# A change to a kernel

A Trainium2 kernel in raw Bass. Each change is traced through the code before it is run; then its result is given, and at the end why.

## The kernel

This version passes the check below. Parts that the changes do not touch are left out, as marked.

~~~python
from contextlib import ExitStack
import concourse.bass as bass
from concourse import mybir
# ... lines 4 to 9 stand in the diff
ACT = mybir.ActivationFunctionType
AX = mybir.AxisListType
MULT, ADD, SUB = ALU.mult, ALU.add, ALU.subtract
P = 128
LN_EPS = 1e-5
RMS_EPS = 1e-6
RSQRT_MAGIC = 0x5F3759DF
RSQRT_STEPS = 10
RMS_EVENTS = 1 + RSQRT_STEPS
HD = 16
GH = 4
HW = 2 * HD
LEAD = 15
PLACE = (0, 1, 3, 2)
TILE = (0, 1, 3, 2)
VALUE_AT = (0, 2, 5)
HEADS_AT = (1, 3, 6, 4)
PROJECTION_TILE = (0, 0, 1, 1, 3, 2, 2)
SRC_SLOTS = (-7, 0, 8, 13)
WEIGHT_SLOTS = (-7, 0, 1, 1, 12, 13)
RMS_SLOTS = (16, 20, 27)
RMS_TILES = (slice(0, 2), slice(3, 4), slice(2, 3))
RMS_OF = (0, 0, 2, 1)
# ... lines 33 to 38 stand in the diff
ROUTE_START = (120, 240)
ROUTER_SLOT = 112
ROUTE_TURN = (18, 26, 42, 50)
ROUTE_NORMAL = (4, 5, 28, 29)
ROUTE_LOGITS, ROUTE_BACK, ROUTE_RANK = 66, 90, 98
ROUTE_GATED = (94, 95, 100, 101)
ROUTE_RELOAD = 124
FIRST_LOAD_SLOT = 343
FIRST_SLOTS = (347, 348, 353, 354)
FIRST_LOW_SLOTS = (348, 349, 356, 357)
FIRST_PRODUCT_SLOTS = (351, 355)
FIRST_COPY_SLOTS = (361, 362)
SECOND_PRODUCT_SLOTS = (365, 369, 373, 377)
NEXT_PRODUCT_SLOT = 386
# ... lines 53 to 61 left out
TR = 112
# ... lines 63 to 67 left out
        self.engine, self.seen = engine, {}
    def wait_ge(self, sem, value):
        if value > self.seen.get(sem.name, 0):
            self.engine.wait_ge(sem, value)
            self.seen[sem.name] = value
# ... lines 73 to 92 left out
def lay_out(k, nc, stack):
    def sem(name):
        return stack.enter_context(nc.semaphore(name))
    def sb(name, shape, dt, scope=stack):
        return scope.enter_context(nc.sbuf_tensor(name, shape, dt))
    k.bank = [stack.enter_context(nc.psum_tensor(f"bank{i}", [P, 512], F32)) for i in range(4)]
    k.score_banks = stack.enter_context(nc.psum_tensor("score_banks", [P, 4, 512], F32))
    k.bank += [k.score_banks[:, i, :] for i in range(4)]
    N, B, D, KD, H = k.N, k.B, k.D, k.KD, k.H
    k.ident32 = sb("ident32", [P, P], F32)
    k.gates = sb("gates", [P, 2], F32)
    k.x_all = sb("x_all", [P, B, D], F32)
    k.ln_raw = sb("ln_raw", [N, B, 6], F32)
    k.ln_mv = sb("ln_mv", [N, B, 2], F32)
    k.ln_var = sb("ln_var", [N, B], F32)
    k.ln_rstd = sb("ln_rstd", [N, B], F32)
    k.ln_tmp = sb("ln_tmp", [N, B], F32)
# ... lines 110 to 112 left out
    k.w_first = [[sb(f"w_first_{n}_{p}", [P, KD, P], F32R) for p in ("hi", "lo")] for n in ("gate", "up")]
# ... lines 114 to 122 left out
    with scope:
        def buf(name, shape, dt):
            return sb(name, shape, dt, scope)
        k.wqT = [carve_r(P, [KD, D], F32R) for _ in range(2)]
        k.wkvT = [carve_r(P, [KD, 2, D], F32R) for _ in range(2)]
        k.ctx_raw = [carve(P, [KD, k.M], F32) for _ in range(2)]
        k.srcT = [[carve_r(P, [KD, P], F32R) for _ in range(2)] for _ in range(2)]
        k.xn = carve(N, [D], F32)
        k.square = carve(P, [D], F32)
        k.k_raw = carve(P, [k.NMT, D], F32)
        k.q_raw = carve(N, [D], F32)
        k.sumsq = [buf(f"sumsq{i}", [P, k.NMT + 1, H], F32) for i in range(2)]
        k.rms = [buf(f"rms{i}", [P, k.NMT + 1, H], F32) for i in range(2)]
        k.rms_tmp = buf("rms_tmp", [P, k.NMT + 1, H], F32)
        k.k_pack = [buf(f"k_pack{t}", [P, H, HW], F16) for t in range(k.NMT)]
        k.q_pack = buf("q_pack", [k.NQ16, 2, H, HW], F16)
        k.kT = [buf(f"kT{i}", [P, H // GH, k.NMT * P], F16) for i in range(2)]
# ... lines 140 to 148 stand in the diff
    def late(name, shape, dt):
        return sb(name, shape, dt)
    k.logitsT = k.rows[0][0:k.E, 0:k.CW]
    k.none_fill = k.rows[0].bitcast(I32)[:, 0:k.E * k.CAP // P]
    k.w_raw = [carve(P, [PART], F32) for _ in range(2)]
    k.rows += [carve(P, [D], F32) for _ in range(2)]
    k.hidden = [carve(P, [max(k.width)], F32) for _ in range(2)]
    k.up_first = carve(P, [k.width[0]], F32)
    k.w_raw += [carve(P, [PART], F32), late("w_raw3", [P, PART], F32)]
    k.w_split = [[[carve_r(P, [PART], F32R) for _ in range(2)] for _ in range(3)]]
    k.xn_both = [xnT0, xnT1]
    k.xnT = [[t[:, x] for x in range(2)] for t in k.xn_both] + [[carve_r(P, [KD, k.width[2]], F32R) for _ in range(2)]]
    k.xnT += [[late(f"xnT_{p}{c}", [P, KD, k.width[c]], F32R)[:] for p in ("hi", "lo")] for c in range(3, NCH)]
    k.w_split += [[[carve_r(P, [PART], F32R) for _ in range(2)] for _ in range(2)] +
                  [[late(f"wdown1_{p}", [P, PART], F32R) for p in ("hi", "lo")]]]
    k.w_split += [[[late(f"w{n}2_{p}", [P, PART], F32R) for p in ("hi", "lo")] for n in ("gate", "up", "down")]]
# ... lines 165 to 167 left out
    k.y_rows = [k.x_all[:, k.tile0[-1] + i, :] for i in range(NT)]
    lay_out_semaphores(k, sem)
def lay_out_routing(k, sb):
    N, E = k.N, k.E
# ... lines 172 to 184 left out
    k.slot = sb("slot", [N, k.B], I32)
    k.token_id = sb("token_id", [N, k.B], I32)
    k.columns = sb("columns", [N, E], F32)
    k.list_base = sb("list_base", [N, E], F32)
    k.before = sb("before", [N, N], F16)
# ... lines 190 to 193 left out
def lay_out_semaphores(k, sem):
    k.x_in = [sem(f"x_in{i}") for i in range(len(X_PARTS))]
    k.ctx_in = [sem(f"ctx_in{i}") for i in ("_even", "_odd", "_rest")]
    k.weights_in = [sem(f"weights_in{i}") for i in range(4)]
    k.gates_in, k.router_in, k.lists_cleared, k.table_out, k.x2_out = (
        sem(n) for n in ("gates_in", "router_in", "lists_cleared", "table_out", "x2_out"))
    k.rows_out = [sem(f"rows_out{i}") for i in range(4)]
    k.x1_out, k.x1_back = ([sem(f"x1_{n}{c}") for c in range(k.NCH)] for n in ("out", "back"))
    k.gates_ready, k.ident32_made, k.constants_made = (
        sem(n) for n in ("gates_ready", "ident32_made", "constants_made"))
    k.w_high, k.w_low, k.rows_cleared = (sem(n) for n in ("w_high", "w_low", "rows_cleared"))
    k.ln_v, k.xn_made = (sem(n) for n in ("ln_v", "xn_made"))
    k.src_turned, k.src_high, k.src_low, k.projected = (
        sem(n) for n in ("src_turned", "src_high", "src_low", "projected"))
    k.v_copied, k.raw_copied, k.squared, k.summed = (
        sem(n) for n in ("v_copied", "raw_copied", "squared", "summed"))
# ... lines 210 to 218 stand in the diff
        sem(n) for n in ("rt_normal", "rt_turned", "rt_high", "rt_low", "rt_small"))
    k.logits_made, k.logits_copied, k.logits_turned, k.gate_tanh, k.ranked, k.xs_made = (
        sem(n) for n in ("logits_made", "logits_copied", "logits_turned", "gate_tanh", "ranked", "xs_made"))
    k.counts_made, k.sweeps_v = (sem(n) for n in ("counts_made", "sweeps_v"))
    k.first_high, k.first_low, k.first_copied, k.spill_moved = (
        sem(n) for n in ("first_high", "first_low", "first_copied", "spill_moved"))
    k.shared_down, k.x2_made, k.y_cleared = (sem(n) for n in ("shared_down", "x2_made", "y_cleared"))
    k.first = sweep_semaphores(sem, "first", it0=16, u0=4)
    k.again = sweep_semaphores(sem, "again", it0=0, u0=0)
class Sweep:
    pass
def sweep_semaphores(sem, name, it0, u0):
    r = Sweep()
    r.name, r.it0, r.u0 = name, it0, u0
    r.w_in = [sem(f"{name}_w_in{i}") for i in range(4)]
    r.w_high, r.w_low = sem(f"{name}_w_high"), sem(f"{name}_w_low")
    r.gu, r.silu, r.mult = sem(f"{name}_gu"), sem(f"{name}_silu"), sem(f"{name}_mult")
    r.h_high, r.h_low, r.routed_down = (sem(f"{name}_{n}") for n in ("h_high", "h_low", "routed_down"))
    r.gate_copied, r.gate_summed = sem(f"{name}_gate_copied"), sem(f"{name}_gate_summed")
    r.ids_in = sem(f"{name}_ids_in")
    r.rows_in = [sem(f"{name}_rows_in{i}") for i in range(4)]
    r.xt_turned, r.xt_high, r.xt_low = (sem(f"{name}_{n}") for n in ("xt_turned", "xt_high", "xt_low"))
    r.residual_in = [sem(f"{name}_residual_in{i}") for i in range(NT)]
    r.y_added = sem(f"{name}_y_added")
    r.y_out = [sem(f"{name}_y_out{i}") for i in range(NT)]
    return r
def preparing(k, s):
# ... lines 246 to 253 stand in the diff
    return 4 * u + (4 if b == k.B - 1 or (b, u) == (k.B - 2, 4) else PV_SLOT)
def route_offsets(s):
    return [(c, s - ROUTE_START[c]) for c in range(EARLY)]
def unit_at(k, s):
    return (s // 24, s % 24 // 12, s % 12 // 4) if 0 <= s < 24 * k.B and s % 4 == 0 else None
def turn_order(k):
    order = []
    for s in range(k.first_slot, k.last_slot):
# ... lines 262 to 268 stand in the diff
    return order, {name: n for n, name in enumerate(order)}
def projection_end(i):
    return (12 * i + 11) * 24 // 84
def taken_slot(i):
    return projection_end(i) + 1
def pe_attention(k):
    PE, w = k.PE, Waits(k.PE)
    for s in range(k.first_slot, k.last_slot):
        if unit_at(k, s + 1):
            pe_scores(k, PE, w, s + 1)
        for b, j in preparing(k, s):
            if j == SRC_SLOTS[2]:
                pe_turn_source(k, PE, w, b)
            for n in range(84):
                if n * 24 // 84 == j:
# ... lines 284 to 290 stand in the diff
                    pe_weighted_values(k, PE, w, b, u // 3, u % 3)
        for c, o in route_offsets(s):
            for j in range(CT):
                if o == ROUTE_TURN[j]:
                    pe_route_turn(k, PE, w, c, j)
            if o == ROUTE_LOGITS:
                pe_route_logits(k, PE, w, c)
            if o == ROUTE_BACK:
                pe_route_back(k, PE, w, c)
            if o == ROUTE_RANK:
                pe_route_rank(k, PE, w, c)
        for which in range(2):
            if s == FIRST_PRODUCT_SLOTS[which]:
                pe_gate_up(k, k.first, PE, w, 0, 0, 0, which, k.xnT[0], k.width[0])
        for n in range(4):
            if s == SECOND_PRODUCT_SLOTS[n]:
                pe_gate_up(k, k.first, PE, w, 0, 0, 1, n // 2, k.xnT[0], k.width[0], n % 2, 2)
        if s == NEXT_PRODUCT_SLOT:
            w.wait_ge(k.rt_low, k.parts_before[2 * CT])
            pe_gate_up(k, k.first, PE, w, 1, 0, 0, 0, k.xnT[1], k.width[1])
    return w
def wait_turn_bank(k, w, name):
    place = k.turn_place[name]
    if place:
        kind, *at = k.turn_names[place - 1]
# ... lines 316 to 322 stand in the diff
    w.wait_ge(k.ident32_made, 2)
    w.wait_ge(k.xn_made, b + 1)
    wait_turn_bank(k, w, ("src", b))
    bank = k.bank[0]
    for j in range(k.KD):
        turned = PE.transpose(bank[:, P * j:P * j + k.N], k.xn[:, P * j:P * j + P], k.ident32[0:k.N, 0:k.N])
    turned.then_inc(k.src_turned, 1)
def pe_project(k, PE, w, b, n):
    i, m = divmod(n, 12)
    t = PROJECTION_TILE[i]
    rows, j, (a, c) = k.rows_of(t), m // 3, PAIR[m % 3]
    place = 7 * b + i
    bank = k.bank[2 + (place + 1) % 2]
# ... lines 336 to 349 left out
def pe_scores(k, PE, w, s):
# ... lines 351 to 354 left out
    w.wait_ge(k.exped, n)
    for r in range(GH):
        block = GH * z + r
        for part in range(2):
            for j in range(GH):
                rows = slice(HW * j, HW * j + HW)
# ... lines 361 to 363 left out
    product.then_inc(k.scored, 1)
def pe_weighted_values(k, PE, w, b, z, t):
    n = 6 * b + 3 * z + t
    m = k.rows_of(t)
    w.wait_ge(k.outs_cleared, 1)
    w.wait_ge(k.v_copied, 3 * b + t + 1)
    w.wait_ge(k.exped, n + 1)
    w.wait_ge(k.outs_taken, 2 * b + z)
    for r in range(GH):
        for j in range(GH):
            product = PE.matmul(k.bank[1][HW * j:HW * j + HD + 1, k.N * r:k.N * r + k.N],
                                k.values[b % 2][0:m, t, 16 * z + GH * r + j, :], k.probs[n % 2][0:m, j, r, :],
                                start=(t == 0 and r == 0), stop=(t == k.NMT - 1 and r == GH - 1),
                                skip_group_check=True)
    product.then_inc(k.weighted, 1)
def pe_turn_outputs(k, PE, w, b, z):
    w.wait_ge(k.outs_taken, 2 * b + z + 1)
# ... lines 381 to 388 stand in the diff
        A.dma_start(k.gates[:, i:i + 1], g.rearrange("(a n) -> a n", a=1).to_broadcast([P, 1])).then_inc(k.gates_in, 16)
    for s in range(k.first_slot, k.last_slot):
        for n in (n for n, at in enumerate(WEIGHT_SLOTS) if prep_start(0) + at == s):
            act_weight_high(k, A, w, n)
        if s == prep_start(0) + 16:
            w.wait_ge(k.constants_made, k.n_constants)
        if unit_at(k, s):
            act_exp(k, A, w, s)
        for b, j in preparing(k, s):
            for p in range(4):
                if j == SRC_SLOTS[p] + 1:
                    act_source_high(k, A, w, b, TILE[p])
        if s == prep_start(0) + 16:
            w.wait_ge(k.gates_in, 32)
            A.activation(k.gates[:], k.gates[:], ACT.Tanh).then_inc(k.gates_ready, 1)
# ... lines 404 to 413 left out
        for b, i in scoring(k, s):
# ... lines 415 to 417 left out
        if s == ROUTER_SLOT:
            w.wait_ge(k.router_in, 16)
            A.activation(k.wrT[0][:], k.w_router_raw[:], ACT.Copy).then_inc(k.router_high, 1)
# ... lines 421 to 434 left out
def weight_views(k, n):
    kind, half = divmod(n, 2)
    j = slice(2 * half, 2 * half + 2)
    split = [t[:, j, :] for t in k.wqT] if kind == 2 else [t[:, j, 1 - kind, :] for t in k.wkvT]
    return k.w_stage[kind % 2][:, j, :], *split
def act_weight_high(k, A, w, n):
    src, high, _ = weight_views(k, n)
    w.wait_ge(k.weights_in[n % 4], 16 * (n // 4 + 1))
    A.activation(high, src, ACT.Copy).then_inc(k.w_high, 1)
def source_views(k, b, t):
    rows = k.rows_of(t)
    if t < k.NMT:
        src = k.ctx_raw[b % 2][:, :, P * t:P * t + rows]
    else:
        src = k.bank[0][:].rearrange("p (k r) -> p k r", k=k.KD)[:, :, 0:rows]
    return src, *(s[:, :, 0:rows] for s in k.srcT[PLACE[t] % 2])
def act_source_high(k, A, w, b, t):
    src, high, _ = source_views(k, b, t)
# ... lines 453 to 460 left out
    A.activation(high, src, ACT.Copy).then_inc(k.src_high, 1)
def projection_bank(k, b, i):
    return k.bank[2 + (7 * b + i + 1) % 2]
def act_take_heads(k, A, w, b, t):
# ... lines 465 to 471 left out
    A.activation(dst, psum, ACT.Copy).then_inc(k.raw_copied, 1)
    w.wait_ge(k.summed, n)
    A.activation(k.square[0:rows, :], psum, ACT.Square).then_inc(k.squared, 1)
def act_copy_values(k, A, w, b, t):
    m = k.rows_of(t)
    psum = projection_bank(k, b, VALUE_AT[t])[0:m, :].rearrange("p (h d) -> p h d", d=HD)
    w.wait_ge(k.projected, 7 * b + VALUE_AT[t] + 1)
    w.wait_ge(k.weighted, 6 * (b - 2) + 3 + t + 1)
    A.activation(k.values[b % 2][0:m, t, :, 0:HD], psum, ACT.Copy).then_inc(k.v_copied, 1)
def pack_views(k, t):
    if t < k.NMT:
        pack = k.k_pack[t]
        return k.rows_of(t), k.k_raw[:, t, :], pack[:].unsqueeze(2)[:, :, :, 0:HD], pack[:, :, HD:HW]
    pack = k.q_pack[0:k.N, 0].rearrange("p h (s d) -> p h s d", s=2)
    return k.N, k.q_raw, pack, k.q_pack[0:k.N, 1, :, 0:HD]
def normed_view(k, t):
    rows = k.rows_of(t)
    return (k.k_raw[0:rows, t, :] if t < k.NMT else k.q_raw[0:rows]).rearrange("p (h d) -> p h d", d=HD)
def act_pack_high(k, A, w, b, t):
    rows, _, high, _ = pack_views(k, t)
    w.wait_ge(k.scaled, 4 * b + PLACE[t] + 1)
    w.wait_ge(k.pack_turned[t], 16 * b)
    src = normed_view(k, t).unsqueeze(2)
    A.activation(high[0:rows], src if t < k.NMT else src.to_broadcast([rows, k.H, 2, HD]), ACT.Copy).then_inc(k.pack_high, 1)
def act_exp(k, A, w, s):
    n = s // 4
    w.wait_ge(k.scored, n + 1)
# ... lines 499 to 508 stand in the diff
    for s in range(k.first_slot, k.last_slot):
        for n in (n for n, at in enumerate(WEIGHT_SLOTS) if prep_start(0) + at == s):
            dve_weight_low(k, V, w, n)
        if s == prep_start(0) + 2:
            w.wait_ge(k.constants_made, 2)
            w.wait_ge(k.ident32_made, 2)
        if s == prep_start(0) + 16:
            w.wait_ge(k.constants_made, k.n_constants)
        for b, j in preparing(k, s):
            for p in range(4):
                if j == SRC_SLOTS[p] + 2:
                    dve_source_low(k, V, w, b, TILE[p])
        for c in range(len(X_PARTS)):
            if c >= 2:
                dve_layer_norm(k, V, w, 0, c, s - X_SLOTS[c])
            elif s == (k.first_slot, prep_start(0) + 7)[c]:
                for step in range(CT + 2):
# ... lines 526 to 532 stand in the diff
            for n in range(7):
                if j == taken_slot(n) + 1 and n not in VALUE_AT:
                    dve_sum_squares(k, V, w, b, PROJECTION_TILE[n])
            for t in range(4):
                if j == PACK_SLOTS[t]:
                    dve_scale(k, V, w, b, t)
                if j == PACK_LOW_SLOTS[t]:
                    dve_pack_low(k, V, w, b, t)
            for g in range(3):
                if j == RMS_SLOTS[g]:
                    dve_rms(k, V, w, b, g)
        for c in range(k.NCH - 1):
            dve_layer_norm(k, V, w, 1, c, s - 96 * (c + 1) - 22)
        if s == ROUTER_SLOT + 1:
# ... lines 547 to 573 left out
        for step in range(CT - 1):
# ... lines 575 to 579 left out
def rsqrt_step(engine, y, t, x, i):
    if i == 0:
        return engine.tensor_scalar(y.bitcast(I32), x.bitcast(I32), -0.5, float(RSQRT_MAGIC), MULT, ADD)
    if i % 3 == 1:
        return engine.scalar_tensor_tensor(out=t, in0=y, scalar=-0.5, in1=y, op0=MULT, op1=MULT)
    if i % 3 == 2:
        return engine.tensor_tensor(t, t, x, MULT)
    return engine.scalar_tensor_tensor(out=y, in0=t, scalar=1.5, in1=y, op0=ADD, op1=MULT)
def dve_weight_low(k, V, w, n):
    src, high, low = weight_views(k, n)
    w.wait_ge(k.w_high, n + 1)
    V.tensor_tensor(low, src, high.bitcast(F32), SUB).then_inc(k.w_low, 1)
def ln_part(x1, c):
    return (CT * c, CT * c + CT) if x1 else X_PARTS[c]
def ln_done(x1, c):
    done = 0
    for at in [(0, i) for i in range(len(X_PARTS))] + [(1, i) for i in range(4)]:
        first, end = ln_part(*at)
        done += 2 * (end - first) + 1 + RSQRT_STEPS
        if at == (x1, c):
            return done
def dve_layer_norm(k, V, w, x1, c, step):
    first, end = ln_part(x1, c)
    before = ln_done(x1, c) - 1 - RSQRT_STEPS
    if 0 <= step < end - first:
        if x1:
            w.wait_ge(k.x1_made, 2 * (first + step + 1))
        else:
            w.wait_ge(k.x_in[c], 16)
        V.bn_stats(k.ln_raw[:, first + step, :], k.x_all[0:k.N, first + step, :]).then_inc(k.ln_v, 1)
    part = slice(first, end)
    if step == CT:
# ... lines 612 to 615 left out
        V.tensor_scalar(k.ln_var[:, part], k.ln_mv[:, part, 1], LN_EPS, None, ADD).then_inc(k.ln_v, 1)
# ... lines 617 to 620 left out
def dve_source_low(k, V, w, b, t):
    src, high, low = source_views(k, b, t)
    w.wait_ge(k.src_high, 4 * b + PLACE[t] + 1)
    V.tensor_tensor(low, src, high.bitcast(F32), SUB).then_inc(k.src_low, 1)
def dve_normalise_x(k, V, w, b):
    w.wait_ge(k.ln_v, ln_done(0, [c for c, (first, end) in enumerate(X_PARTS) if first <= b < end][0]))
    w.wait_ge(k.src_turned, b)
    V.tensor_scalar(k.xn, k.x_all[0:k.N, b, :], k.ln_mv[:, b, 0:1], k.ln_rstd[:, b:b + 1], SUB, MULT).then_inc(k.xn_made, 1)
def dve_sum_squares(k, V, w, b, t):
# ... lines 630 to 633 left out
    V.tensor_reduce(k.sumsq[b % 2][0:rows, t, :], k.square[0:rows, :].rearrange("p (h d) -> p h d", d=HD),
                    AX.X, ADD).then_inc(k.summed, 1)
def dve_rms(k, V, w, b, g):
    tiles = RMS_TILES[g]
    s, root, tmp = (t[:, tiles, :] for t in (k.sumsq[b % 2], k.rms[b % 2], k.rms_tmp))
    before = RMS_EVENTS * (3 * b + g)
    w.wait_ge(k.summed, 4 * b + 2 + g)
    V.tensor_scalar(s, s, 1.0 / HD, RMS_EPS, MULT, ADD).then_inc(k.rms_v, 1)
    w.wait_ge(k.scaled, 4 * (b - 2) + 2 + g)
    for step in range(RSQRT_STEPS):
        w.wait_ge(k.rms_v, before + step + 1)
        rsqrt_step(V, root, tmp, s, step).then_inc(k.rms_v, 1)
def dve_scale(k, V, w, b, t):
    rows, src, _, _ = pack_views(k, t)
    n = 4 * b + PLACE[t]
    w.wait_ge(k.rms_v, RMS_EVENTS * (3 * b + RMS_OF[t] + 1))
    w.wait_ge(k.raw_copied, n + 1)
    V.tensor_tensor(normed_view(k, t), src[0:rows].rearrange("p (h d) -> p h d", d=HD),
                    k.rms[b % 2][0:rows, t, :].unsqueeze(2).to_broadcast([rows, k.H, HD]), MULT).then_inc(k.scaled, 1)
def dve_pack_low(k, V, w, b, t):
# ... lines 654 to 676 stand in the diff
    w.wait_ge(k.ident32_made, 1)
    G.affine_select(out=k.ident32[:], in_=k.ident32[:], compare_op=ALU.not_equal, fill=1.0, base=0,
                    pattern=[[-1, P]], channel_multiplier=1).then_inc(k.ident32_made, 1)
    for t in k.sumsq:
        G.memset(t[:], 1.0).then_inc(k.constants_made, 1)
# ... lines 682 to 691 stand in the diff
                    pool_store_gated(k, G, w, c, j)
            if o == ROUTE_RELOAD:
                pool_reload(k, G, w, c)
        if s == FIRST_LOAD_SLOT:
            w.wait_ge(k.src_low, 4 * k.B)
            w.wait_ge(k.src_turned, k.B)
            for t in k.rows[2:4]:
                G.memset(t[:], 0.0).then_inc(k.rows_cleared, 1)
    return w
def route_bank(k, c, i):
    return k.bank[0] if c < EARLY else k.bank[2 + route_place(c, i) % 2]
def route_place(c, i):
    return 2 + 7 * (c - EARLY) + i
# ... lines 705 to 726 left out
def token_parts(k, t0, t1):
    parts = []
    for c in range(k.NCH):
        first, end = max(t0, P * k.tile0[c]), min(t1, P * k.tile0[c] + k.width[c])
        if first < end:
            parts.append((c, slice(first - P * k.tile0[c], end - P * k.tile0[c]), slice(first - t0, end - t0)))
# ... lines 733 to 735 left out
def pe_route_turn(k, PE, w, c, j):
    w.wait_ge(k.rt_normal, CT * c + j + 1)
    wait_route_bank(k, w, c, j)
    bank, rows = route_bank(k, c, j), k.rows[row_buffer(k, c, j)]
    for i in range(k.KD):
        turned = PE.transpose(bank[:, P * i:P * i + k.N], rows[0:k.N, P * i:P * i + P], k.ident32[0:k.N, 0:k.N])
    turned.then_inc(k.rt_turned, 1)
def pe_route_logits(k, PE, w, c):
    bank = route_bank(k, c, CT)
# ... lines 745 to 753 left out
def pe_route_back(k, PE, w, c):
    bank = route_bank(k, c, CT + 1)
    w.wait_ge(k.logits_copied, c + 1)
    wait_route_bank(k, w, c, CT + 1)
    for i in range(CT):
        turned = PE.transpose(bank[0:k.N, k.E * i:k.E * i + k.E], k.logitsT[:, k.N * i:k.N * i + k.N],
                              k.ident32[0:k.E, 0:k.E])
    turned.then_inc(k.logits_turned, 1)
def pe_route_rank(k, PE, w, c):
    bank = route_bank(k, c, CT + 2)
    w.wait_ge(k.moe_constants, k.n_moe_constants)
# ... lines 765 to 782 left out
def act_route_high(k, A, w, c, j):
# ... lines 784 to 787 left out
    for chunk, columns, part in token_parts(k, t0, t0 + k.N):
        A.activation(turned_part(k, c, chunk, 0)[:, :, columns], turned_rows(k, route_bank(k, c, j), k.N)[:, :, part],
                     ACT.Copy).then_inc(k.rt_high, 1)
def act_route_logits(k, A, w, c):
    w.wait_ge(k.logits_made, c + 1)
    w.wait_ge(k.logits_turned, c)
    A.activation(k.logitsT, route_bank(k, c, CT)[0:k.E, 0:k.CW], ACT.Copy).then_inc(k.logits_copied, 1)
# ... lines 795 to 804 left out
def dve_route_normal(k, V, w, c, j):
# ... lines 806 to 812 left out
    V.tensor_scalar(k.rows[i][0:k.N, :], k.x_all[0:k.N, b, :], k.ln_mv[:, b, 0:1], k.ln_rstd[:, b:b + 1],
                    SUB, MULT).then_inc(k.rt_normal, 1)
# ... lines 815 to 822 left out
    before = ROUTE_V * c
# ... lines 824 to 829 left out
def dve_route_gate(k, V, w, c):
    b0, before = CT * c, ROUTE_V * c
# ... lines 832 to 835 left out
    V.tensor_scalar(k.gate[:], k.gate[:], 0.5, 0.5, MULT, ADD).then_inc(k.rt_small, 1)
# ... lines 837 to 839 left out
    V.tensor_tensor(k.gate_rstd[:], k.gate[:], k.ln_rstd[:, b0:b0 + CT], MULT).then_inc(k.rt_small, 1)
    w.wait_ge(k.rt_small, before + 11)
    w.wait_ge(k.moe_constants, k.n_moe_constants)
    V.tensor_tensor(k.onehot[:], k.columns[:].unsqueeze(1).to_broadcast([k.N, CT, k.E]),
                    k.expert[:].unsqueeze(2).to_broadcast([k.N, CT, k.E]), ALU.is_equal).then_inc(k.rt_small, 1)
def dve_route_gated(k, V, w, c, j):
# ... lines 846 to 850 left out
    V.tensor_scalar(k.rows[i][0:k.N, :], k.x_all[0:k.N, b, :], k.ln_mv[:, b, 0:1], k.gate_rstd[:, j:j + 1],
                    SUB, MULT).then_inc(k.xs_made, 1)
def dve_route_place(k, V, w, c):
    before = ROUTE_V * c
    w.wait_ge(k.rt_small, before + 13)
    V.tensor_reduce(k.chunk_count[:], k.onehot[:].rearrange("n j e -> n e j"), AX.X, ADD).then_inc(k.rt_small, 1)
    w.wait_ge(k.ranked, c + 1)
    V.tensor_tensor(k.place[:], route_bank(k, c, CT + 2)[0:k.N, 0:CT * k.E].rearrange("n (j e) -> n j e", j=CT),
                    k.list_base[:].unsqueeze(1).to_broadcast([k.N, CT, k.E]), ADD).then_inc(k.rt_small, 1)
    w.wait_ge(k.rt_small, before + 14)
    V.tensor_tensor(k.counted[:, (c + 1) % 2, :], k.chunk_count[:], k.counted[:, c % 2, :],
                    ADD).then_inc(k.rt_small, 1)
    w.wait_ge(k.rt_small, before + 15)
    V.tensor_tensor(k.place[:], k.place[:], k.onehot[:], MULT).then_inc(k.rt_small, 1)
def dve_route_slot(k, V, w, c):
    b0, before = CT * c, ROUTE_V * c
    w.wait_ge(k.rt_small, before + 17)
    V.tensor_reduce(k.slot_f[:], k.place[:], AX.X, ADD).then_inc(k.rt_small, 1)
# ... lines 869 to 894 left out
        G.indirect_dma_start(k.lists, bass.IndirectOffsetOnAxis(ap=k.slot[:, b:b + 1], axis=0),
                             k.token_id[:, b:b + 1], None).then_inc(k.table_out, 16)
# ... lines 897 to 904 left out
def chunk_rows(k, c):
    first, end = k.tile0[c], k.tile0[c + 1]
    whole = min(end, k.T // P)
    parts = [(P, slice(P * first, P * whole), slice(first, whole))]
    if whole < end:
        parts.append((k.T - P * whole, slice(P * whole, k.T), slice(whole, end)))
    return parts
def pool_reload(k, G, w, c):
    w.wait_ge(k.x1_out[c], 16)
    w.wait_ge(k.xs_made, k.tile0[c + 1])
    for rows, tokens, tiles in chunk_rows(k, c):
        G.dma_start(k.x_all[0:rows, tiles, :],
                    k.x1_rows[tokens, :].rearrange("(t p) d -> p t d", p=rows)).then_inc(k.x1_back[c], 16)
def pool_moe_constants(k, G, w):
    G.iota(k.token_id[:], [[k.N, k.B]], base=0, channel_multiplier=1).then_inc(k.moe_constants, 1)
# ... lines 920 to 928 left out
    G.affine_select(out=k.before[:], in_=k.ones16[:], compare_op=ALU.is_gt, fill=0.0, base=0,
                    pattern=[[1, k.N]], channel_multiplier=-1).then_inc(k.moe_constants, 1)
# ... lines 931 to 937 left out
def sp_load_weights(k, SP, w, kind, half):
    w.wait_ge(k.w_low, 2 * (kind - 1))
    j = slice(2 * half, 2 * half + 2)
    SP.dma_start(k.w_stage[kind % 2][:, j, :], (k.w_v, k.w_k, k.w_q)[kind][:, j, :]).then_inc(k.weights_in[2 * (kind % 2) + half], 16)
def sp_load_context(k, SP, w, b, tiles=slice(0, None)):
    if b >= 2:
        w.wait_ge(k.src_low, 4 * (b - 1))
    keys = slice(P * (tiles.start or 0), P * tiles.stop if tiles.stop else k.M)
    n = 2 if tiles.start else b % 2
    SP.dma_start(k.ctx_raw[b % 2][:, :, keys], k.ctxT[b][:, :, keys]).then_inc(k.ctx_in[n], 16)
def sp_load_x(k, SP, c):
    part = slice(*X_PARTS[c])
    SP.dma_start(k.x_all[0:k.N, part, :], k.x[part].rearrange("b n d -> n b d")).then_inc(k.x_in[c], 16)
def sp_store_x1(k, SP, w, c):
    w.wait_ge(k.x1_made, 2 * CT * (c + 1))
    SP.dma_start(k.x1_rows[k.CW * c:k.CW * c + k.CW, :].rearrange("(b n) d -> n b d", n=k.N),
                 k.x_all[0:k.N, CT * c:CT * c + CT, :]).then_inc(k.x1_out[c], 16)
def sp_turn_pack(k, SP, w, b, t):
    w.wait_ge(k.pack_low, 4 * b + PLACE[t] + 1)
    w.wait_ge(k.scored, 6 * (b - 1))
    if t < k.NMT:
        src, dst = k.k_pack[t][:].rearrange("p h c -> p (h c)"), k.kT[b % 2][:, :, P * t:P * t + P]
# ... lines 960 to 965 stand in the diff
    sp_load_weights(k, SP, w, 0, 0)
    sp_load_context(k, SP, w, 0, slice(0, 1))
    sp_load_weights(k, SP, w, 0, 1)
    for half in range(2):
        sp_load_weights(k, SP, w, 1, half)
    sp_load_context(k, SP, w, 0, slice(1, None))
    sp_load_x(k, SP, 1)
    for half in range(2):
        sp_load_weights(k, SP, w, 2, half)
    sp_load_context(k, SP, w, 1)
    SP.dma_start(k.w_router_raw[:], k.w_router).then_inc(k.router_in, 16)
    for c in range(2, len(X_PARTS)):
        sp_load_x(k, SP, c)
    for s in range(k.first_slot, k.last_slot):
        for b, j in preparing(k, s):
            for t in range(4):
                if j == PACK_LOW_SLOTS[t]:
# ... lines 983 to 988 stand in the diff
        if s == FIRST_LOAD_SLOT:
            w.wait_ge(k.src_low, 4 * k.B)
            for part in range(2):
                sp_load_part(k, k.first, SP, w, part)
    w.wait_ge(k.pack_low, 4 * k.B)
    sp_load_part(k, k.first, SP, w, 2)
    return w
def part_source(k, r, part):
    u, which = divmod(part, 3)
    if u < r.u0:
        gate_up, down, q = k.w_sh_gate_up, k.w_sh_down, u
    else:
        e, q = divmod(u - r.u0, k.NQ)
# ... lines 1002 to 1008 left out
def sp_load_part(k, r, SP, w, part):
    src = part_source(k, r, part)
    w.wait_ge(r.w_low, part - 3)
    SP.dma_start(k.w_raw[part % 4][:].rearrange("p (a c) -> p a c", a=src.shape[1]), src).then_inc(r.w_in[part % 4], 16)
# ... lines 1013 to 1019 left out
def first_views(k, n):
    j, which = divmod(n, 2)
    src, high, low = (t[:].rearrange("p (k f) -> p k f", k=k.KD)[:, :, P * j:P * j + P]
                      for t in (k.w_raw[which], *k.w_split[0][which]))
    return (src, *(t[:] for t in k.w_first[which])) if j == 0 else (src, high, low)
def act_first_high(k, A, w, n):
    src, high, _ = first_views(k, n)
    w.wait_ge(k.first.w_in[n % 2], 16)
    if n >= 2:
        w.wait_ge(k.projected, 7 * k.B)
    A.activation(high, src, ACT.Copy).then_inc(k.first_high if n < 2 else k.first.w_high, 1)
def dve_first_low(k, V, w, n):
    src, high, low = first_views(k, n)
    w.wait_ge(k.first_high if n < 2 else k.first.w_high, n % 2 + 1)
    V.tensor_tensor(low, src, high.bitcast(F32), SUB).then_inc(k.first_low if n < 2 else k.first.w_low, 1)
def dve_first_copy(k, V, w, which):
    w.wait_ge(k.first.gu, which + 1)
    w.wait_ge(k.pack_low, 4 * k.B)
    V.tensor_copy((k.hidden[0], k.up_first)[which][:, 0:k.width[0]],
                  k.bank[product_bank(k.first, 0, 0, which)][:, 0:k.width[0]]).then_inc(k.first_copied, 1)
def act_part_high(k, r, A, w, part):
# ... lines 1041 to 1044 left out
    A.activation(k.w_split[u % 3][which][0][:], k.w_raw[part % 4][:], ACT.Copy).then_inc(r.w_high, 1)
# ... lines 1046 to 1054 left out
def pe_gate_up(k, r, PE, w, it, u, j, which, xs, width, share=0, shares=1):
    bank = k.bank[product_bank(r, it, j, which)]
    weight = [t[:].rearrange("p (k f) -> p k f", k=k.KD)[:, :, P * j:P * j + P] for t in k.w_split[u % 3][which]]
    taken = (r.silu, r.mult)[which]
    if it < min(r.it0, CT) and j == 0:
        weight = [t[:] for t in k.w_first[which]]
        w.wait_ge(k.first_low, which + 1)
    else:
        w.wait_ge(r.w_low, 3 * u + which + 1)
    if r.it0 and it == 0:
        if j == 0:
            w.wait_ge((k.v_copied, k.squared)[which], (k.NMT, k.NMT + 1)[which] * k.B)
        else:
            w.wait_ge(k.first_copied, which + 1)
    elif r.it0 and it == 1:
# ... lines 1070 to 1076 stand in the diff
    for i in range(k.KD * share // shares, k.KD * (share + 1) // shares):
        for n, (a, x) in enumerate(PAIR):
            made = PE.matmul(bank[:, 0:width], weight[a][:, i, :], xs[x][:, i, 0:width],
                             start=(i == 0 and n == 0), stop=(i == k.KD - 1 and n == 2))
    if share == shares - 1:
        made.then_inc(r.gu, 1)
def pe_expert_gate(k, r, PE, w, n, j):
    it, u, xs = r.it0 + n, r.u0 + n, k.xn_both[n // k.NQ % 2]
    bank = k.bank[product_bank(r, it, j, 0)]
    high, low = (t[:].rearrange("p (k f) -> p k f", k=k.KD)[:, :, P * j:P * j + P] for t in k.w_split[u % 3][0])
    w.wait_ge(r.w_low, 3 * u + 1)
    if n:
        w.wait_ge(r.gate_summed, 2 * n + j - 1)
    else:
# ... lines 1091 to 1096 left out
def act_copy_gate(k, r, A, w, n, j):
# ... lines 1098 to 1100 left out
    A.activation(k.hidden[j][:, 0:SLOTS], k.bank[product_bank(r, it, j, 0)][:, SLOTS:2 * SLOTS],
                 ACT.Copy).then_inc(r.gate_copied, 1)
def dve_sum_gate(k, r, V, w, n, j):
    gate = k.hidden[j][:, 0:SLOTS]
    w.wait_ge(r.gate_copied, 2 * n + j + 1)
    V.tensor_tensor(gate, k.bank[product_bank(r, r.it0 + n, j, 0)][:, 0:SLOTS], gate, ADD).then_inc(r.gate_summed, 1)
# ... lines 1107 to 1118 left out
def act_h_high(k, r, A, w, it, j, width):
# ... lines 1120 to 1124 left out
    A.activation(k.hT[it % 2][0][:, j, 0:width], k.hidden[j][:, 0:width], ACT.Copy).then_inc(r.h_high, 1)
def dve_mult(k, r, V, w, it, j, width):
# ... lines 1127 to 1133 left out
    V.tensor_tensor(h, up[:, 0:width], h, MULT).then_inc(r.mult, 1)
# ... lines 1135 to 1196 left out
        for chunk, step in route_at(point + j):
            pe_route(k, PE, w, chunk, step)
def act_shared(k, A, w):
    r = k.first
    w.wait_ge(k.pack_low, 4 * k.B)
    for it in range(16):
        point = shared_points(it)
        for j in range(KF):
# ... lines 1205 to 1210 left out
            if (it, j) == (0, 0):
                act_silu(k, r, A, w, 0, 1, k.width[0])
                w.wait_ge(k.x1_made, 2 * k.B)
# ... lines 1214 to 1224 left out
def act_shared_out(k, A, w, it, point):
    q, c = divmod(it, 4)
    for j in range(CT):
        for chunk, step in route_at(point + j):
            act_route(k, A, w, chunk, step)
    if q == k.NQ - 1:
        w.wait_ge(k.x2_made, shared_downs(k, it + 1))
        for rows, tokens, tiles in chunk_rows(k, c):
            A.dma_start(k.x2_rows[tokens, :].rearrange("(t p) d -> p t d", p=rows),
                        k.x_all[0:rows, tiles, :]).then_inc(k.x2_out, 16)
def dve_shared(k, V, w):
    r = k.first
    w.wait_ge(k.x1_made, 2 * k.B)
    for it in range(16):
        point = shared_points(it)
        for j in range(KF):
            for p in (point, point + 1):
                for step, at in enumerate(LAST_NORM_POINTS):
                    if p == at:
# ... lines 1244 to 1261 left out
def dve_shared_add(k, V, w, it, point):
    q, c = divmod(it, 4)
    for j in range(4):
        t = k.tile0[c] + j
        for chunk, step in route_at(point + j):
            dve_route(k, V, w, chunk, step)
        if t < k.tile0[c + 1]:
# ... lines 1269 to 1274 left out
            V.scalar_tensor_tensor(out=k.x_all[0:rows, t, :], in0=k.bank[4 + j][0:rows, :],
                                   scalar=k.gates[0:rows, 1:2], in1=k.x_all[0:rows, t, :], op0=MULT,
                                   op1=ADD).then_inc(k.x2_made, 1)
def dve_count_sweeps(k, V, w):
# ... lines 1279 to 1283 left out
    V.tensor_reduce(k.sweeps_f[:, 1:2], k.sweep_edges[:], AX.X, ADD).then_inc(k.sweeps_v, 1)
    w.wait_ge(k.sweeps_v, 3)
    V.tensor_copy(k.sweeps[:], k.sweeps_f[:, 1:2]).then_inc(k.sweeps_v, 1)
def pool_shared(k, G, w):
    r = k.first
    w.wait_ge(k.projected, 7 * k.B)
    for x in range(2):
        G.tensor_copy(k.xnT[EARLY][x][:, :, 0:k.spilled], k.spill[x][:]).then_inc(k.spill_moved, 1)
    w.wait_ge(k.x1_made, 2 * k.B)
# ... lines 1293 to 1295 left out
        for chunk, step in route_at(point):
            pool_route(k, G, w, chunk, step)
    w.wait_ge(k.xs_made, k.B)
# ... lines 1299 to 1302 left out
def sp_shared(k, SP, w):
    w.wait_ge(k.x1_made, 2 * k.B)
    sp_store_x1(k, SP, w, k.NCH - 1)
    for part in range(3, n_parts(k, k.first)):
        sp_load_part(k, k.first, SP, w, part)
def turned_bank(e, i):
    return 2 + i if e == 0 else 4 + NT * (e % 2) + i
def pe_turn_rows(k, r, PE, w, e, i):
# ... lines 1311 to 1318 left out
    bank = k.bank[turned_bank(e, i)]
    for j in range(k.KD):
        turned = PE.transpose(bank[:, P * j:P * j + TR], k.rows[n % 4][0:TR, P * j:P * j + P], k.ident32[0:TR, 0:TR])
    turned.then_inc(r.xt_turned, 1)
def act_rows_high(k, r, A, w, e, i):
# ... lines 1324 to 1329 left out
    A.activation(k.xnT[e % 2][0][:, :, TR * i:TR * i + TR], turned_rows(k, k.bank[turned_bank(e, i)], TR),
                 ACT.Copy).then_inc(r.xt_high, 1)
# ... lines 1332 to 1335 left out
def act_load_ids(k, r, A, w, index):
    if r is k.first:
        w.wait_ge(k.table_out, 16 * k.B)
        sweep = slice(0, 1)
# ... lines 1340 to 1439 left out
def dve_add_residual(k, r, V, w, e):
    for i in range(NT):
        w.wait_ge(r.routed_down, NT * (4 * e + 3) + i + 1)
        w.wait_ge(r.residual_in[i], 16 * (e + 1))
        V.scalar_tensor_tensor(out=k.y_rows[i][0:TR, :], in0=k.bank[4 + NT * (e % 2) + i][0:TR, :],
                               scalar=k.gates[0:TR, 1:2], in1=k.y_rows[i][0:TR, :], op0=MULT, op1=ADD).then_inc(r.y_added, 1)
# ... lines 1446 to 1454 left out
        w.wait_ge(r.y_out[i], 16 * k.E)
def build_program(nc, x, ctxT, g_xattn, g_ffn, w_q, w_k, w_v, w_router, w_gate_up, w_down,
                  w_sh_gate_up, w_sh_down, out):
    k = Kernel()
    k.PE, k.A, k.V, k.G, k.SP = nc.tensor, nc.scalar, nc.vector, nc.gpsimd, nc.sync
    k.x, k.ctxT, k.g_xattn, k.g_ffn, k.w_q, k.w_k, k.w_v = x, ctxT, g_xattn, g_ffn, w_q, w_k, w_v
    k.w_router, k.w_gate_up, k.w_down = w_router, w_gate_up, w_down
    k.w_sh_gate_up, k.w_sh_down = w_sh_gate_up, w_sh_down
    k.B, k.N, k.D = x.shape
    k.M = ctxT.shape[3]
    k.KD, k.H = k.D // P, k.D // HD
    k.NMT = -(-k.M // P)
    k.NQ16 = -(-k.N // 16) * 16
# ... lines 1468 to 1474 stand in the diff
    k.tile0 = [tiles // k.NCH * c for c in range(k.NCH)] + [tiles]
    k.width = [min(k.T, P * k.tile0[c + 1]) - P * k.tile0[c] for c in range(k.NCH)]
    k.EARLY_T = EARLY * k.CW
    k.parts_before = [sum(len(token_parts(k, k.N * i, k.N * i + k.N)) for i in range(b)) for b in range(k.B + 1)]
    k.spilled = k.EARLY_T - P * k.tile0[EARLY]
    k.MAX_SWEEPS = -(-k.T // SLOTS)
    k.CAP = k.MAX_SWEEPS * SLOTS
    k.gated_rows = nc.dram_tensor("gated_rows", (k.T, k.D), F32).ap()
    k.x1_rows = nc.dram_tensor("x1_rows", (k.T, k.D), F32).ap()
    k.x2_rows = nc.dram_tensor("x2_rows", (k.T, k.D), F32).ap()
    k.out_rows = out.rearrange("b n d -> (b n) d")
    k.lists = nc.dram_tensor("expert_lists", (k.E * k.CAP, 1), I32).ap()
    stack = ExitStack()
    with stack:
        lay_out(k, nc, stack)
        w = sp_attention(k)
        sp_shared(k, k.SP, w)
# ... lines 1492 to 1516 left out
def sweep_again(k, nc, index):
    r = k.again
    w = Waits(k.SP)
    for part in range(n_parts(k, r)):
        sp_load_part(k, r, k.SP, w, part)
# ... lines 1522 to 1573 left out
~~~

## The check

Each version is built for the chip and then run in the instruction-level simulator with its race detector on. The run must end, and the outputs must be finite and agree with the reference within bounds. A version can fail by a data race, a semaphore race, a deadlock, NaN or inf, wrong values, a read of memory that it has not written, or a refusal by the build. The simulator fills memory that was never written with NaN and refuses most reads of bytes that still belong to an earlier tile.

## Change 1, to the kernel above

~~~diff
--- before.py
+++ after.py
@@ -4,6 +4,7 @@
 F32 = mybir.dt.float32
 F32R = mybir.dt.float32r
 F16 = mybir.dt.float16
+U16 = mybir.dt.uint16
 I32 = mybir.dt.int32
 U32 = mybir.dt.uint32
 ALU = mybir.AluOpType
@@ -33,6 +34,8 @@
 PACK_SLOTS = (18, 19, 31, 22)
 PACK_LOW_SLOTS = (23, 25, 33, 24)
 PV_SLOT = 2
+OUT_TURN_SLOTS = (17, 27)
+OUT_JOIN_SLOTS = (25, 33)
 X_PARTS = ((0, 1), (1, 2), (2, 4), (4, 8), (8, 12), (12, 16))
 X_SLOTS = (None, None, -2, 22, 46, 70)
 EARLY = 2
@@ -140,9 +143,10 @@
         k.qT = [buf(f"qT{i}", [P, 2, H // GH, k.NQ16], F16) for i in range(2)]
         k.values = [buf(f"values{i}", [P, k.NMT, H, HD + 1], F32) for i in range(2)]
         k.probs = [buf(f"probs{i}", [P, GH, GH, N], F32) for i in range(2)]
-        k.outT = [buf(f"outT{i}", [P, 4, N], F32) for i in range(2)]
-        k.heads_out = buf("heads_out", [N, H // 2, HD], F32)
-        k.inv_sum = buf("inv_sum", [N, H], F32)
+        k.outT = [buf(f"outT{i}", [P, 2, GH, P], U16) for i in range(2)]
+        k.outs = buf("outs", [P, 2, GH, P], U16)
+        k.heads_out = buf("heads_out", [N, H // 2, HD + 1], F32)
+        k.inv_sum = buf("inv_sum", [N, H // 2], F32)
     NCH = k.NCH
     PART = KD * FQ
     carve_r, carve = carver(arena_r), carver(arena)
@@ -210,9 +214,11 @@
     k.rms_v, k.scaled = (sem(n) for n in ("rms_v", "scaled"))
     k.pack_high, k.pack_low = (sem(n) for n in ("pack_high", "pack_low"))
     k.pack_turned = [sem(f"pack_turned{t}") for t in range(4)]
-    k.scored, k.exped, k.weighted, k.outs_cleared, k.outs_taken, k.out_turned, k.finish_v, k.x1_made = (
-        sem(n) for n in ("scored", "exped", "weighted", "outs_cleared", "outs_taken", "out_turned",
+    k.scored, k.exped, k.weighted, k.outs_cleared, k.outs_taken, k.outs_joined, k.finish_v, k.x1_made = (
+        sem(n) for n in ("scored", "exped", "weighted", "outs_cleared", "outs_taken", "outs_joined",
                          "finish_v", "x1_made"))
+    k.outs_turned = sem("outs_turned")
+    k.last_out_turned, k.inverted, k.outs_divided = (sem(n) for n in ("last_out_turned", "inverted", "outs_divided"))
     k.moe_constants, k.router_high, k.router_low = (
         sem(n) for n in ("moe_constants", "router_high", "router_low"))
     k.rt_normal, k.rt_turned, k.rt_high, k.rt_low, k.rt_small = (
@@ -246,8 +252,7 @@
     return [(b, s - prep_start(b)) for b in range(k.B) if -8 <= s - prep_start(b) < 40]
 def prep_start(b):
     return 24 * (b - 2) + LEAD
-def out_slots(k, b):
-    return (30, 34) if b + 1 < k.B else (14, 27)
+LAST_OUT_SLOTS = (14, 27)
 def scoring(k, s):
     return [(b, s - 24 * b) for b in range(k.B) if 0 <= s - 24 * b < 40]
 def pv_slot(k, b, u):
@@ -262,7 +267,7 @@
         for b, j in preparing(k, s):
             order += [("src", b)] if j == SRC_SLOTS[2] else []
         for b, i in scoring(k, s):
-            order += [("out", b, z) for z in range(2) if i == out_slots(k, b)[z]]
+            order += [("out", b, z) for z in range(2) if b == k.B - 1 and i == LAST_OUT_SLOTS[z]]
         for c, o in route_offsets(s):
             order += [("route", c, i) for i, at in enumerate((*ROUTE_TURN, ROUTE_LOGITS, ROUTE_BACK, ROUTE_RANK))
                       if o == at]
@@ -284,7 +289,7 @@
                     pe_project(k, PE, w, b, n)
         for b, i in scoring(k, s):
             for z in range(2):
-                if i == out_slots(k, b)[z]:
+                if b == k.B - 1 and i == LAST_OUT_SLOTS[z]:
                     pe_turn_outputs(k, PE, w, b, z)
             for u in range(6):
                 if i == pv_slot(k, b, u):
@@ -316,7 +321,7 @@
         if kind == "src":
             w.wait_ge(k.src_low, 4 * at[0] + 3)
         elif kind == "out":
-            w.wait_ge(k.finish_v, 4 * at[0] + 2 * at[1] + 2)
+            w.wait_ge(k.finish_v, 2 * at[1] + 2)
         else:
             wait_route_taken(k, w, *at)
 def pe_turn_source(k, PE, w, b):
@@ -381,8 +386,8 @@
     wait_turn_bank(k, w, ("out", b, z))
     bank = k.bank[0]
     for j in range(4):
-        turned = PE.transpose(bank[0:k.N, P * j:P * j + P], k.outT[z][:, j, :], k.ident32[:])
-    turned.then_inc(k.out_turned, 1)
+        turned = PE.transpose(bank[0:k.N, P * j:P * j + P], last_outs(k, z)[:, j, :], k.ident32[:])
+    turned.then_inc(k.last_out_turned, 1)
 def act_attention(k):
     A, w = k.A, Waits(k.A)
     for i, g in enumerate((k.g_xattn, k.g_ffn)):
@@ -499,10 +504,18 @@
     w.wait_ge(k.weighted, n - 1)
     A.activation(k.probs[n % 2][:], k.score_banks[:, :, 0:GH * k.N].rearrange("p j (r n) -> p j r n", r=GH),
                  ACT.Exp, scale=float(HD) ** -0.5).then_inc(k.exped, 1)
+def last_outs(k, z):
+    whole = k.outT[z][:].rearrange("p h r n -> p (h r n)").bitcast(F32)
+    return whole[:, 0:GH * k.N].rearrange("p (r n) -> p r n", r=GH)
 def act_take_outputs(k, A, w, b, z):
     w.wait_ge(k.weighted, 6 * b + 3 * z + 3)
-    w.wait_ge(k.out_turned, 2 * b + z - 1)
-    A.activation(k.outT[z][:], k.bank[1][:, 0:4 * k.N].rearrange("p (r n) -> p r n", r=4), ACT.Copy).then_inc(k.outs_taken, 1)
+    w.wait_ge(k.outs_turned, 16 * (2 * b + z - 1) if b else 0)
+    src = k.bank[1][:, 0:GH * k.N]
+    if b + 1 < k.B:
+        halves = src.bitcast(U16).rearrange("p (r n h) -> p h r n", r=GH, h=2)
+        A.activation(k.outT[z][:, :, :, 0:k.N], halves, ACT.Copy).then_inc(k.outs_taken, 1)
+    else:
+        A.activation(last_outs(k, z), src.rearrange("p (r n) -> p r n", r=GH), ACT.Copy).then_inc(k.outs_taken, 1)
 def dve_attention(k):
     V, w = k.V, Waits(k.V)
     V.memset(k.bank[1][:, 0:GH * k.N], 0.0).then_inc(k.outs_cleared, 1)
@@ -526,7 +539,10 @@
                     dve_layer_norm(k, V, w, 0, c, step)
         for b, i in scoring(k, s):
             for z in range(2):
-                dve_finish(k, V, w, b, z, i - out_slots(k, b)[z] - 1)
+                if b == k.B - 1 and i == LAST_OUT_SLOTS[z] + 1:
+                    dve_finish_last(k, V, w, b, z)
+                if b + 1 < k.B and i == OUT_JOIN_SLOTS[z] + 2:
+                    dve_invert(k, V, w, b, z)
         for b, j in preparing(k, s):
             if j == SRC_SLOTS[2] - 2:
                 dve_normalise_x(k, V, w, b)
@@ -654,23 +670,43 @@
     rows, _, high, low = pack_views(k, t)
     w.wait_ge(k.pack_high, 4 * b + PLACE[t] + 1)
     V.tensor_tensor(low[0:rows], normed_view(k, t), high[0:rows, :, 0, :], SUB).then_inc(k.pack_low, 1)
-def dve_finish(k, V, w, b, z, step):
+def finish_views(k, b, z):
+    x = k.x_all[0:k.N, b, :].rearrange("p (h d) -> p h d", d=HD)[:, 16 * z:16 * z + 16, :]
+    return x, k.heads_out[:], k.heads_out[:, :, 0:HD]
+def dve_invert(k, V, w, b, z):
     n = 2 * b + z
-    heads = slice(16 * z, 16 * z + 16)
-    turned = k.bank[0][0:k.N, :].rearrange("n (h c) -> n h c", c=32)
-    o = k.heads_out[:]
-    xb = k.x_all[0:k.N, b, :].rearrange("p (h d) -> p h d", d=HD)[:, heads, :]
-    if step == 0:
-        w.wait_ge(k.out_turned, n + 1)
-        V.reciprocal(k.inv_sum[:, heads], turned[:, :, HD]).then_inc(k.finish_v, 1)
-        w.wait_ge(k.finish_v, 2 * n + 1)
-        w.wait_ge(k.x1_made, n)
-        V.tensor_tensor(o, turned[:, :, 0:HD], k.inv_sum[:, heads].unsqueeze(2).to_broadcast([k.N, 16, HD]),
-                        MULT).then_inc(k.finish_v, 1)
-    if step == (3 if b + 1 < k.B else 1):
-        w.wait_ge(k.gates_ready, 1)
-        w.wait_ge(k.finish_v, 2 * n + 2)
-        V.scalar_tensor_tensor(out=xb, in0=o, scalar=k.gates[0:k.N, 0:1], in1=xb, op0=MULT, op1=ADD).then_inc(k.x1_made, 1)
+    w.wait_ge(k.outs_joined, n + 1)
+    w.wait_ge(k.outs_divided, n)
+    V.reciprocal(k.inv_sum[:], k.heads_out[:, :, HD]).then_inc(k.inverted, 1)
+    w.wait_ge(k.gates_ready, 1)
+    w.wait_ge(k.inverted, 2 * n + 1)
+    V.tensor_scalar(k.inv_sum[:], k.inv_sum[:], k.gates[0:k.N, 0:1], None, MULT).then_inc(k.inverted, 1)
+def dve_finish_last(k, V, w, b, z):
+    x, _, o = finish_views(k, b, z)
+    turned = k.bank[0][0:k.N, :].rearrange("n (h c) -> n h c", c=2 * HD)
+    w.wait_ge(k.x1_made, 2 * b + z)
+    w.wait_ge(k.last_out_turned, z + 1)
+    V.reciprocal(k.inv_sum[:], turned[:, :, HD]).then_inc(k.finish_v, 1)
+    w.wait_ge(k.finish_v, 2 * z + 1)
+    V.tensor_tensor(o, turned[:, :, 0:HD], k.inv_sum[:].unsqueeze(2).to_broadcast([k.N, 16, HD]),
+                    MULT).then_inc(k.finish_v, 1)
+    w.wait_ge(k.gates_ready, 1)
+    w.wait_ge(k.finish_v, 2 * z + 2)
+    V.scalar_tensor_tensor(out=x, in0=o, scalar=k.gates[0:k.N, 0:1], in1=x, op0=MULT, op1=ADD).then_inc(k.x1_made, 1)
+def pool_join(k, G, w, b, z):
+    n = 2 * b + z
+    apart = k.outs[0:k.N].rearrange("n h r (j c) -> n h (r j) c", c=2 * HD)[:, :, :, 0:HD + 1]
+    joined = k.heads_out[:].rearrange("n g c -> n (g c)").bitcast(U16)
+    w.wait_ge(k.outs_turned, 16 * (n + 1))
+    w.wait_ge(k.x1_made, n)
+    G.tensor_copy(joined.rearrange("n (g c h) -> n h g c", c=HD + 1, h=2), apart).then_inc(k.outs_joined, 1)
+def pool_finish(k, G, w, b, z):
+    n = 2 * b + z
+    x, _, o = finish_views(k, b, z)
+    w.wait_ge(k.inverted, 2 * n + 2)
+    G.tensor_tensor(o, o, k.inv_sum[:].unsqueeze(2).to_broadcast([k.N, 16, HD]), MULT).then_inc(k.outs_divided, 1)
+    w.wait_ge(k.outs_divided, n + 1)
+    G.tensor_tensor(x, x, o, ADD).then_inc(k.x1_made, 1)
 def pool_attention(k):
     G, w = k.G, Waits(k.G)
     G.memset(k.ident32[:], 0.0).then_inc(k.ident32_made, 1)
@@ -682,10 +718,16 @@
     for t in k.values:
         G.memset(t[:, :, :, HD:HD + 1], 1.0).then_inc(k.constants_made, 1)
     w.wait_ge(k.src_low, 2)
-    for t in k.k_pack + [k.q_pack]:
+    for t in k.k_pack + [k.q_pack] + k.outT:
         G.memset(t[:].bitcast(F32), 0.0).then_inc(k.constants_made, 1)
     pool_moe_constants(k, G, w)
     for s in range(k.first_slot, k.last_slot):
+        for b, i in scoring(k, s):
+            for z in range(2):
+                if b + 1 < k.B and i == OUT_JOIN_SLOTS[z]:
+                    pool_join(k, G, w, b, z)
+                if b + 1 < k.B and i == OUT_JOIN_SLOTS[z] + 3:
+                    pool_finish(k, G, w, b, z)
         for c, o in route_offsets(s):
             for j in range(CT):
                 if o == ROUTE_GATED[j]:
@@ -960,6 +1002,11 @@
     else:
         src, dst = k.q_pack[:].rearrange("p s h c -> p (s h c)"), k.qT[b % 2][:].rearrange("p s a n -> p (s a) n")
     SP.dma_start(dst, src, transpose=True).then_inc(k.pack_turned[t], 16)
+def sp_turn_outputs(k, SP, w, b, z):
+    w.wait_ge(k.outs_taken, 2 * b + z + 1)
+    w.wait_ge(k.outs_joined, 2 * b + z)
+    src = k.outT[z][:].rearrange("p h r n -> p (h r n)")
+    SP.dma_start(k.outs[:].rearrange("n h r c -> n (h r) c"), src, transpose=True).then_inc(k.outs_turned, 16)
 def sp_attention(k):
     SP, w = k.SP, Waits(k.SP)
     sp_load_x(k, SP, 0)
@@ -983,6 +1030,10 @@
                     sp_turn_pack(k, SP, w, b, t)
             if j == SRC_SLOTS[3] + 2 and b + 2 < k.B:
                 sp_load_context(k, SP, w, b + 2)
+        for b, i in scoring(k, s):
+            for z in range(2):
+                if b + 1 < k.B and i == OUT_TURN_SLOTS[z]:
+                    sp_turn_outputs(k, SP, w, b, z)
         for c in range(k.NCH - 1):
             if s == 24 * CT * (c + 1) + 27:
                 sp_store_x1(k, SP, w, c)
@@ -1070,7 +1121,7 @@
         w.wait_ge(k.exped, 6 * k.B)
     elif it <= r.it0:
         if r.it0 and it == 2:
-            w.wait_ge(k.finish_v, 4 * k.B)
+            w.wait_ge(k.finish_v, 4)
         w.wait_ge(taken, 2 * it + (j if it < r.it0 else 0))
     else:
         w.wait_ge(taken, 2 * it + j - 1)
@@ -1468,7 +1519,7 @@
     k.rows_of = lambda t: min(P, k.M - P * t) if t < k.NMT else k.N
     k.first_slot, k.last_slot = prep_start(0) - 8, 24 * k.B + 6
     k.turn_names, k.turn_place = turn_order(k)
-    k.n_constants, k.n_moe_constants = 2 + 2 + 4, 8
+    k.n_constants, k.n_moe_constants = 2 + 2 + 4 + 2, 8
     k.E, k.F = w_down.shape[0], w_down.shape[1]
     k.T, k.NCH, k.CW, k.NQ = k.B * k.N, k.B // CT, CT * k.N, k.F // FQ
     tiles = -(-k.T // P)
~~~

### Trace

**Step 1. Hunks in order.**
- `U16` is added.
- `OUT_TURN_SLOTS = (17, 27)` and `OUT_JOIN_SLOTS = (25, 33)` are added.
- `outT` becomes two u16 `[P, 2, GH, P]` buffers, `outs` is new, `heads_out` gets 17 columns, `inv_sum` shrinks to `H // 2`.
- Semaphores: `out_turned` goes; `outs_joined`, `outs_turned`, `last_out_turned`, `inverted`, `outs_divided` come.
- `out_slots` becomes `LAST_OUT_SLOTS`; `turn_order`, `pe_attention`, `wait_turn_bank` and `pe_turn_outputs` (bank 0) keep only the last batch.
- `act_take_outputs` copies bank 1 as u16 halves, or as fp32 for the last batch.
- `dve_finish` splits into `dve_invert`, `dve_finish_last`, `pool_join`, `pool_finish`.
- Pool memsets `outT` and gets join and finish slots; SP gets `sp_turn_outputs`.
- The `finish_v` wait at it 2 becomes 4; `n_constants` grows by 2.

**Step 2. Buffers and layout.** `values` is indexed `16 * z + GH * r + j`, at PSUM rows `HW * j` and columns `k.N * r`. `outT[c, h, r, n]` holds the u16 half h of that word. The source is `[128, 1024]`, and the destination `"n h r c -> n (h r) c"` is `[128, 8, 128]`, so `outs[n, h, r, c] = outT[c, h, r, n]`. This is the shape of the existing `k_pack` to `kT` transpose (H·HW = 32·32 = 1024). In `apart`, r has stride 128 and j has stride 32, so `(r j)` merges into 16 heads at stride 32, in the order 4r + j. That matches the heads `16z..16z+15`. `joined` puts h innermost, which rebuilds each fp32 word low half first, as the bitcast took it. Shapes `[N, 2, 16, 17]` agree on both sides.

**Step 3. Do u16 values survive the copies?** ScalarE and GpSimd compute in fp32, and every u16 integer is below 2^24, so nothing is lost. ScalarE reads PSUM in u16: the Trainium skill's PSUM page allows reads of any dtype at element alignment, and its narrow-write danger concerns writes only. Here the write goes to SBUF. In `pool_join` and `pool_finish` GpSimd touches only `outs`, `heads_out`, `inv_sum` and `x_all`, none of them PSUM. DMA transpose is issued from SP with 2-byte elements, beside `sp_turn_pack` on the same SP stream, so the DMA page's two-stream corruption does not arise.

**Step 4. Unwritten bytes?** The transpose reads all 128 columns of each (h, r), while ACT writes `0:k.N`. The tail is written by `for t in k.k_pack + [k.q_pack] + k.outT`. Memset count: 2 `sumsq`, 2 `values`, 4 packs, 2 `outT`, giving 10 = `2 + 2 + 4 + 2`. ACT waits for `n_constants` at slot -33 + 16 = -17, before any take, and SP waits on ACT's `outs_taken`. PSUM rows 17..31 of each group are zeroed by the memset behind `outs_cleared`. `outs` is wholly written by each DMA.

**Step 5. Overwrites of `outT` and `outs`.** Take n waits `16 * (n - 1)`, that is, transpose n-2, the last reader of that z. For b = 0 there is none. n = 3 needs 32 (turns 0 and 1). n = 31 needs 480, exactly the 30 turns of b < 15. `outs_turned` is shared by successive DMAs, so could a partial count fool a wait? Turn n waits `outs_joined >= n`, and join n-1 waited for `16 * n`; only one such DMA is ever in flight. The same wait protects `outs` from being overwritten before join n-1 read it.

**Step 6. `heads_out`, `inv_sum`, `x_all`.** Join n waits `x1_made >= n`, so finish n-1 is complete. Invert n waits `outs_joined >= n + 1` and `outs_divided >= n`; its second op waits `inverted >= 2n + 1`. Finish waits `2n + 2`, and its add waits `outs_divided >= n + 1`, which covers the Pool-to-Pool dependency. Pool has no `x_in` wait, but DVE waited `x_in` for that b in `bn_stats`, whose results pass through `ln_v` and `xn_made` long before `inverted`. `dve_normalise_x` reads of x are ordered through `xn_made`, PE and the score chain.

**Step 7. Two incrementers of `x1_made`.** Pool does 30, DVE the last 2. `dve_finish_last` waits `2 * b + z` = 30, then 31, before its increment, so no wait can be met by a mixed order. Its `finish_v` values are 1, 2, then 3, 4; its waits are 1, 2, 3, 4. `wait_turn_bank` uses `2 * at[1] + 2` = 2, 4, and the it-2 wait uses 4. All agree.

**Step 8. Cycles?** For b: take z=0 is needed by PE at slot 14, turn at 17, join 25, invert 27, finish 28; z=1: turn 27, join 33, invert 35, finish 36. Turn 2b+1 at 27 needs the join at 25; turn (b+1, 0) at 41 needs the join at 33. Join (b+1, 0) at 49 needs the finish at 36. SP at s = 123 issues turn (4, 1), needing join (4, 0) at 121, then the store needing finish (3, 1) at 108. `dve_layer_norm` for x1 c=0 at 118..121 needs that too. Last trip: finish (14, 1) is at 372, invert at 371, and `dve_finish_last` starts at 375; `last_slot` is 390. Pool's wait at 343 for `src_low` 64 depends on DVE up to about 342, while the next DVE wait on Pool is invert (13, 1) at 347. Pool's route waits at s look to DVE at about s; DVE looks to Pool two slots back. No cycle shows. The ACT call sites of `act_take_outputs` are left out, though PE's waits bound them.

**Step 9. The last batch in fp32.** `last_outs` is 512 words per partition, of which GH·N are used, and N ≤ 128. It is written by ACT after 480 on `outs_turned`, and read by PE after `outs_taken`. Transposes give `[N, 128]` per j, and `turned` splits into 16 heads of 32, the same order. `o` and the turned view are both `[N, 16, 16]`. `inv_sum` z=1 is safe behind `x1_made` 31.

**Step 10. Reuse after the scope.** `late` tensors may take the bytes of `outT`, `outs` and `heads_out`. SP's part 3 load and the ACT and DVE shared work follow `w.wait_ge(k.x1_made, 2 * k.B)`, behind the last readers. Growth is under 4 KiB for any N above about 70, and the total cannot be formed from the printed lines. Removed names `out_turned`, `out_slots` and `dve_finish` appear in no printed line afterwards; left-out lines cannot be checked.

**Step 11. Weighing.** No fault was found. The riskiest new access is the transpose into the single `outs` buffer; `w.wait_ge(k.outs_joined, 2 * b + z)` closes it. Remaining doubt lies in space and unseen lines. The forecast is that the version should pass.

Verdict before the run: it passes the check (chance of passing: 83 in 100).

### Result

The version passed the check. It also gave the right result on a Trainium2 chip.

## Why change 1 passed

A near version was refused by the build:

~~~text
ValueError: I-567: Engine Pool is invalid for TensorScalarPtr instruction. Must be DVE. A scalar_tensor_tensor runs only on the Vector engine (DVE), and the compiler refuses the program. Use nc.vector.scalar_tensor_tensor
  line 1620, in kernel: build_program(nc, *args, out)
  line 1542, in build_program: w = pool_attention(k)
  line 728, in pool_attention: pool_finish(k, G, w, b, z)
  line 707, in pool_finish: G.scalar_tensor_tensor(out=x, in0=o, scalar=k.gates[0:k.N, 0:1], in1=x, op0=MULT, op1=ADD).then_inc(k.x1_made, 1)
~~~

From that version to this one:

~~~diff
--- before.py
+++ after.py
@@ -679,11 +679,14 @@
     w.wait_ge(k.outs_divided, n)
     V.reciprocal(k.inv_sum[:], k.heads_out[:, :, HD]).then_inc(k.inverted, 1)
+    w.wait_ge(k.gates_ready, 1)
+    w.wait_ge(k.inverted, 2 * n + 1)
+    V.tensor_scalar(k.inv_sum[:], k.inv_sum[:], k.gates[0:k.N, 0:1], None, MULT).then_inc(k.inverted, 1)
 def dve_finish_last(k, V, w, b, z):
     x, _, o = finish_views(k, b, z)
     turned = k.bank[0][0:k.N, :].rearrange("n (h c) -> n h c", c=2 * HD)
+    w.wait_ge(k.x1_made, 2 * b + z)
     w.wait_ge(k.last_out_turned, z + 1)
     V.reciprocal(k.inv_sum[:], turned[:, :, HD]).then_inc(k.finish_v, 1)
     w.wait_ge(k.finish_v, 2 * z + 1)
-    w.wait_ge(k.x1_made, 2 * b + z)
     V.tensor_tensor(o, turned[:, :, 0:HD], k.inv_sum[:].unsqueeze(2).to_broadcast([k.N, 16, HD]),
                     MULT).then_inc(k.finish_v, 1)
@@ -701,9 +704,8 @@
     n = 2 * b + z
     x, _, o = finish_views(k, b, z)
-    w.wait_ge(k.inverted, n + 1)
+    w.wait_ge(k.inverted, 2 * n + 2)
     G.tensor_tensor(o, o, k.inv_sum[:].unsqueeze(2).to_broadcast([k.N, 16, HD]), MULT).then_inc(k.outs_divided, 1)
-    w.wait_ge(k.gates_ready, 1)
     w.wait_ge(k.outs_divided, n + 1)
-    G.scalar_tensor_tensor(out=x, in0=o, scalar=k.gates[0:k.N, 0:1], in1=x, op0=MULT, op1=ADD).then_inc(k.x1_made, 1)
+    G.tensor_tensor(x, x, o, ADD).then_inc(k.x1_made, 1)
 def pool_attention(k):
     G, w = k.G, Waits(k.G)
~~~

The place most easily broken is the gated add now done on Pool. The earlier `dve_finish` used one `scalar_tensor_tensor` on the Vector engine. `pool_finish` must instead use operations that Pool accepts. The near version kept `G.scalar_tensor_tensor(out=x, in0=o, scalar=k.gates[0:k.N, 0:1], in1=x, op0=MULT, op1=ADD)`, and the message says that instruction "Must be DVE".

The passing version folds the gate into the reciprocal on DVE: `V.tensor_scalar(k.inv_sum[:], k.inv_sum[:], k.gates[0:k.N, 0:1], None, MULT)`. Pool is left with two `G.tensor_tensor` calls, a multiply and `G.tensor_tensor(x, x, o, ADD)`. The rule comes from the message.

Each `dve_invert` now increments `inverted` twice, so `w.wait_ge(k.inverted, 2 * n + 2)` makes Pool read the gated reciprocal.

The near version also waited `x1_made` only after the reciprocal in `dve_finish_last`. The passing version waits `2 * b + z` first, so for z = 0 the value 30 shows that Pool's finish 29 has read `inv_sum`. The build stopped before that order could matter, so a race there is not run.

For the shared `outs` buffer, `w.wait_ge(k.outs_joined, 2 * b + z)` holds the next transpose until the previous join has read it.

The trace in hindsight. Steps 5 to 7 decided the ordering: transposes, joins, inverts and finishes recount correctly, with Pool giving 30 of the `x1_made` increments and DVE 2. Step 9 is false in "written by ACT after 480": that holds for z = 1, while z = 0 is n = 30 and waits 16 * 29 = 464, which still covers turn 28, its last reader. Step 10 is too broad in placing all the ACT shared work behind the `x1_made` wait: in `act_shared` the printed call `act_silu(k, r, A, w, 0, 1, k.width[0])` comes before `w.wait_ge(k.x1_made, 2 * k.B)`. Step 3 checked which memories Pool touches but never whether Pool runs the instruction kinds, the point on which the near version was refused. Step 8 left the ACT call sites open and step 10 the space total and unseen uses of removed names; the pass settles these for this build and simulator run.

To carry over. When work moves from the Vector engine to Pool, check each instruction kind against Pool, not only its operands' memories; a `scalar_tensor_tensor` must stay on DVE. If it is split, recount the semaphore increments the consumer waits for.
